# A change to a kernel

A Trainium2 kernel in raw Bass. Each change is traced through the code before it is run; then its result is given, and at the end why.

## The inputs

From the reference program:

~~~python
kernel_name = 'mk_adj_preln_d2_adj_r2_5b7474'
_drawn_inputs = setup_inputs
def setup_inputs(seed: int=0):
    np.random.seed(seed)
    _w = jnp.asarray
    def _rec_inputs():
        import jax
        import jax.numpy as jnp
        _gk = jax.random.key(seed)
        x = -0.000929 + 1 * jax.random.normal(jax.random.fold_in(_gk, 1), (4096, 128), jnp.float32)
        _w = (1.0 + jnp.arange(4096, dtype=jnp.float32)) ** (-0.5)
        _w = _w / _w.mean()
        _pij = jnp.clip(0.000976562 * _w[:, None] * _w[None, :], 0.0, 1.0)
        _a = jax.random.uniform(jax.random.fold_in(_gk, 2), (4096, 4096)) < _pij
        adj = _a.astype(jnp.int32)
        return (x, adj)
    x, adj = _rec_inputs()
    def _L0_gnn_setup():
        import jax, jax.numpy as jnp
        import numpy as np
        NEG_INF = -9000000000000000.0
        ALPHA = 0.2
        key = jax.random.key(seed)
        k1, k2, k3, k4 = jax.random.split(key, 4)
        N, F_IN, H, D = (4096, 128, 4, 32)
        h = jax.random.normal(k1, (N, F_IN), dtype=jnp.float32)
        adj = jax.random.randint(k2, (N, N), 0, 2, dtype=jnp.int32)
        W = jax.random.normal(k3, (F_IN, H * D), dtype=jnp.float32) * (1.0 / np.sqrt(F_IN))
        a = jax.random.normal(k4, (1, H, 2 * D), dtype=jnp.float32)
        return {'h': h, 'adj': adj, 'W': W, 'a': a}
    _L0_gnn_all = _L0_gnn_setup()
    _L0_gnn_in = {k: v for k, v in _L0_gnn_all.items() if k in ('W', 'a')}
    del _L0_gnn_all
    def _L1_gnn_setup():
        import jax, jax.numpy as jnp
        import numpy as np
        from jax import lax
        N = 4096
        D = 128
        CHUNK = 128
        key = jax.random.key(seed)
        k1, k2 = jax.random.split(key)
        x = jax.random.normal(k1, (N, D), dtype=jnp.float32)
        adj = jax.random.randint(k2, (N, N), 0, 2, dtype=jnp.int32)
        return {'x': x, 'adj': adj}
    _L1_gnn_all = _L1_gnn_setup()
    _L1_gnn_in = {k: v for k, v in _L1_gnn_all.items() if k in ()}
    del _L1_gnn_all
    return {'x': x, 'adj': adj, 'L0_gnn_W': _L0_gnn_in['W'], 'L0_gnn_a': _L0_gnn_in['a']}
def setup_inputs(seed=0):
    import zlib
    import numpy as np
    out = dict(_drawn_inputs(seed))
    spreads = {}
    factors = {}
    for name, (base, spread) in spreads.items():
        noise = np.random.default_rng([zlib.crc32(name.encode()), seed]).standard_normal(out[name].shape)
        drawn = base * np.exp(spread * noise) if base else spread * noise
        out[name] = jnp.asarray(drawn.astype(out[name].dtype))
    for name, factor in factors.items():
        out[name] = (out[name] * factor).astype(out[name].dtype)
    return out
~~~

## The kernel

This version passes the check below. Parts that the changes do not touch are left out, as marked.

~~~python
import itertools
from contextlib import ExitStack
import concourse.bass as bass
from concourse import mybir
F32 = mybir.dt.float32
I32 = mybir.dt.int32
I16 = mybir.dt.int16
BF16 = mybir.dt.bfloat16
F16 = mybir.dt.float16
ALU = mybir.AluOpType
ACT = mybir.ActivationFunctionType
AX = mybir.AxisListType.X
P = 128
# ... lines 14 to 17 left out
    def __init__(self, eng, sem, base=0):
        self.eng, self.sem, self.base, self.n = eng, sem, base, 0
# ... lines 20 to 23 left out
def general_path(nc, x, adj, W, a, out):
    N, D = x.shape
    H = a.shape[1]
    HD = a.shape[2] // 2
    T = N // P
    TG = 4
    NGRP = T // TG
    WX = D + 2 * H
    x_v = x.rearrange("(t p) d -> p t d", p=P)
    out_v = out.rearrange("(t p) d -> p t d", p=P)
    with ExitStack() as top:
        def sb(name, shape, dt=F32):
            return top.enter_context(nc.sbuf_tensor(name, shape, dt))
        ps = top.enter_context(nc.psum_tensor("ps", [P, 8, 512], F32))
        ident = sb("ident", [P, P])
# ... lines 39 to 48 left out
        adjt = sb("adjt", [P, N], I32)
# ... lines 50 to 56 left out
        hp = sb("hp", [P, D])
        pooled = sb("pooled", [P, 8])
        def layernorm(tag, load_x):
            with ExitStack() as ctx:
                def sem(name):
                    return ctx.enter_context(nc.semaphore(f"{tag}_{name}"))
# ... lines 63 to 65 left out
                tr_done = sem("tr_done"); hT_ready = sem("hT_ready")
# ... lines 67 to 69 left out
                def _(sp):
# ... lines 71 to 75 left out
                def _(pool):
# ... lines 77 to 81 left out
                G = 8
                NC_ = T // G
                @block.vector
                def _(dve):
# ... lines 86 to 114 left out
                def _(act):
# ... lines 116 to 135 left out
                def _(pe):
# ... lines 137 to 162 left out
        def dense_attention():
            with ExitStack() as ctx:
                def sem(name):
                    return ctx.enter_context(nc.semaphore(f"g0_{name}"))
                adj_in = sem("adj_in"); x_in = sem("x_in"); chain = sem("chain"); e_ready = sem("e_ready"); p_ready = sem("p_ready")
# ... lines 168 to 173 left out
                def _(sp):
# ... lines 175 to 178 left out
                def _(dve):
                    nc.vector.memset(hp[:, :], 0.0).then_inc(tile_done, 1)
                    dve.wait_ge(tile_done, 1)
                    with dve.Fori(0, T) as t:
# ... lines 183 to 198 left out
                        nc.vector.tensor_scalar(u[:, 0:D], hp[:, :], 0.0, None, ALU.min).then_inc(elu_in, 1)
# ... lines 200 to 204 left out
                        nc.vector.tensor_scalar(xt, hp[:, :], 1.0, None, ALU.mult).then_inc(tile_done, 1)
                        dve.wait_ge(tile_done, t + 2)
                @block.scalar
                def _(act):
# ... lines 209 to 220 left out
                def _(pe):
# ... lines 222 to 243 left out
        def dense_max():
            with ExitStack() as ctx:
                def sem(name):
                    return ctx.enter_context(nc.semaphore(f"g1_{name}"))
                NB = 4
                mask_in = [sem(f"mask_in{b}") for b in range(NB)]
                row_done = sem("row_done"); copied = sem("copied"); tr_done = sem("tr_done"); summed = sem("summed"); out_done = sem("out_done")
# ... lines 251 to 253 left out
                def _(sp):
                    with sp.Fori(0, N // NB) as i:
                        for b in range(NB):
                            sp.wait_ge(copied, i * NB + NB)
                            sp.dma_start(tb[:, b, :].bitcast(I32), adj[bass.ds(i * NB + b, 1), :].broadcast_to([P, N])).then_inc(mask_in[b], 16)
                    sp.wait_ge(summed, T)
                    sp.dma_start(out_v, hn[:, :, :]).then_inc(out_done, 16)
                    sp.wait_ge(out_done, 16)
                @block.vector
                def _(dve):
                    nc.vector.memset(pooled[:, 0:NB], 0.0).then_inc(copied, NB)
                    dve.wait_ge(copied, NB)
                    with dve.Fori(0, N // NB) as i:
                        for b in range(NB):
                            dve.wait_ge(mask_in[b], i * 16 + 16)
                            nc.vector.memset(pooled[:, NB:NB + 1], 0.0)
                            nc.vector.tensor_tensor_reduce(out=u[:, :], in0=hT[:, :], in1=tb[:, b, :].bitcast(I32), scale=1.0, scalar=0.0,
                                                           op0=ALU.mult, op1=ALU.max, accum_out=pooled[:, b:b + 1]).then_inc(row_done, 1)
                            dve.wait_ge(row_done, i * NB + b + 1)
                        nc.vector.tensor_scalar(outT[:, bass.ds(i * NB, NB)], pooled[:, 0:NB], 1.0, None, ALU.mult).then_inc(copied, NB)
                        dve.wait_ge(copied, i * NB + 2 * NB)
                    for t in range(T):
                        dve.wait_ge(tr_done, t + 1)
                        nc.vector.tensor_tensor(hn[:, t, :], ps[:, t % 4, 0:D], xs[:, t, :], ALU.add).then_inc(summed, 1)
                @block.tensor
                def _(pe):
                    pe.wait_ge(copied, N + NB)
                    for t in range(T):
                        if t >= 4:
                            pe.wait_ge(summed, t - 3)
                        nc.tensor.transpose(ps[:, t % 4, 0:P], outT[:, t * P:(t + 1) * P], ident[:, :]).then_inc(tr_done, 1)
        layernorm("ln0", True)
# ... lines 286 to 307 stand in the diff
        return 16
    return 8 if unit[3] == 8 * unit[4] else unit[3]
BITS = 8
BIG = 1e30
WORD = 2.0 ** -25
class Plan:
    def __init__(self, tiles):
        self.batches = edge_batches(tiles)
        self.units = [u for b in self.batches for u in b]
        self.n, self.nb = len(self.units), len(self.batches)
        self.unit0, self.size, self.at, self.block0, self.free_after = [], [], [], [], []
        self.off = []
        self.unit_block0 = []
        n = un = 0
        for k, batch in enumerate(self.batches):
            size = sum(u[5] for u in batch)
# ... lines 324 to 329 left out
            self.unit_block0 += [n + o for o in offs]
            n += size
        users = [[0, 1]] + [[k] for k in range(2, self.nb)]
        room = [max(sum(self.size[k] for k in u) for u in users[s::3]) for s in range(3)]
        for i, user in enumerate(users):
            at = sum(room[:i % 3])
            for k in user:
# ... lines 337 to 343 stand in the diff
            for u in batch:
                self.word_at.append(at)
                at += 8 * u[4]
            self.word_room = max(self.word_room, at)
        self.blocks = n
        self.last = [max(i for i in range(self.n) if self.units[i][0] == t) for t in range(tiles)]
        self.batch_of_unit = [k for k, b in enumerate(self.batches) for _ in b]
# ... lines 351 to 360 left out
    def tiles(self, k):
        return sorted({u[0] for j in self.whole(k) for u in self.batches[j]})
def edge_path(nc, x, adj, W, a, out, top, missed):
    N, D = x.shape
    H = a.shape[1]
    HD = a.shape[2] // 2
    T = N // P
    WX = D + 2 * H
    C = N // BITS
    plan = Plan(T)
    RING = plan.ring
    NV, NB, NBT = plan.n, plan.blocks, plan.nb
    MAXB = max(g[5] for g in plan.units)
    NA = 6
    wh_table = nc.dram_tensor("wh_table", [N, WX], F32).ap()
    h1_table = nc.dram_tensor("h1_table", [N, D], F32).ap()
    def sb(name, shape, dt=F32):
        return top.enter_context(nc.sbuf_tensor(name, shape, dt))
    ps = top.enter_context(nc.psum_tensor("psf", [P, 8, 512], F32))
    ident = sb("identf", [P, P])
    identb = sb("identb", [P, P], BF16)
    iota = sb("iota", [P, P], I16)
    xs = sb("xsf", [P, T, D])
    idx = sb("idx", [P, NB], I32)
    meta = sb("meta", [P, NB, 3])
    kq = sb("kq", [P, NB])
    last_q = sb("last_q", [P, NB])
    keep = sb("keep", [P, NB], BF16)
# ... lines 389 to 394 stand in the diff
            return ctx.enter_context(nc.sbuf_tensor(name, shape, dt))
        def sem(name):
            return ctx.enter_context(nc.semaphore(name))
        U = max(len(b) for b in plan.batches)
        XW = max(len(b) * (plan.wide(k) + plan.third(k, H)) for k, b in enumerate(plan.batches))
        SK = max(sum(u[5] for u in b) * b[0][3] for b in plan.batches)
# ... lines 401 to 404 left out
        G = sbl("G", [P, RING, WX])
# ... lines 406 to 431 left out
        part = sbl("part", [P, max(len(b) * b[0][4] for b in plan.batches)])
# ... lines 433 to 441 left out
        assert max(b[0][3] for b in plan.batches[2:]) <= HALO and SCANNED * H <= P
# ... lines 443 to 460 left out
        ag = sbl("ag", [P, 2, U, D + H])
        den = sbl("den", [P, U, H])
        hp = sbl("hp_f", [P, U, D])
# ... lines 464 to 472 left out
        half = sbl("half", [P, T])
# ... lines 474 to 478 left out
        adj_in = [sem(f"adj_in{b}") for b in range(NA)]
        packed, words_used, words_summed = sem("packed"), sem("words_used"), sem("words_summed")
# ... lines 481 to 487 left out
        x_ready, off_done, r_ready, xb_ready = sem("x_ready"), sem("off_done"), sem("r_ready"), sem("xb_ready")
        mid_ready, near_ready = sem("mid_ready"), sem("near_ready")
        none_ready, dnone_ready = sem("none_ready"), sem("dnone_ready")
        sel_read, sel_done, oqt_done, oq_ready, idx_ready = sem("sel_read"), sem("sel_done"), sem("oqt_done"), sem("oq_ready"), sem("idx_ready")
        gathered = [sem(f"gathered{b}") for b in range(2)]
        e2_ready, rowe_done, max_ready, mback_done = sem("e2_ready"), sem("rowe_done"), sem("max_ready"), sem("mback_done")
        lr_ready, lines_done, ends_ready, mline_ready, mline_done = (sem("lr_ready"), sem("lines_done"), sem("ends_ready"),
                                                                     sem("mline_ready"), sem("mline_done"))
        d_ready, p_ready, g_ready, agg_done = sem("d_ready"), sem("p_ready"), sem("g_ready"), sem("agg_done")
        ag_ready = sem("ag_ready")
# ... lines 498 to 504 stand in the diff
        for k in range(NBT):
            oq_n.append(oq_n[-1] + -(-plan.size[k] // 8) + (k >= 2))
        gat_need, tot = [], [0, 0]
        for k in range(NBT):
            tot[k % 2] += 16 * plan.size[k]
            gat_need.append(tot[k % 2])
        NWH = sum(len(tile_rows(wh_table, t, t + 4)) for t in range(0, T, 4))
        POINTS = 4
# ... lines 513 to 519 stand in the diff
                return plan.last[0] + 1
            part = (TAKE[k] * (j + 1) // POINTS if k else TAKE[0] if j >= 0 else 0) if k < len(TAKE) else 0
            tiles = sum(TAKE[:k]) + part
            return plan.last[min(tiles, T - 1)] + 1
# ... lines 524 to 527 left out
        assert all(taken(k, POINTS - 1) >= plan.unit0[k + 1] + len(plan.batches[k + 1]) for k in range(NBT - 1))
        @block.sync
        def _(sp):
            sp.dma_start(wx[:, 0:D], W).then_inc(w_in, 16)
            sp.dma_start(abc[:, :], a.rearrange("o h k -> o (h k)").broadcast_to([P, 2 * D])).then_inc(w_in, 16)
            def load_adj(m):
# ... lines 534 to 541 stand in the diff
                if c in (1, 2):
# ... lines 543 to 548 stand in the diff
            for f, (lo, hi) in enumerate(FLAGS):
                sp.wait_ge(keep_copied, f + 1)
                sp.dma_start(keep_table[lo:hi, :], keepT[0:hi - lo, f, :]).then_inc(keep_stored, 16)
                sp.wait_ge(keep_stored, 16 * (f + 1))
                for c in range(lo, hi, 30):
                    d = min(c + 30, hi)
                    sp.dma_start(flags[:, c * P:d * P], line[:, c * P:d * P].broadcast_to([P, (d - c) * P])).then_inc(flags_in, 16)
                    loads += 1
            sp.wait_ge(flags_in, 16 * loads)
        @block.gpsimd
        def _(pool):
# ... lines 560 to 563 left out
            nc.gpsimd.memset(half[:, :], -0.5).then_inc(consts, 1)
# ... lines 565 to 568 left out
            nc.gpsimd.tensor_scalar(cnum[:, :], cnum[:, :], 2.0 ** -12, None, ALU.mult).then_inc(consts, 1)
# ... lines 570 to 580 left out
            nc.gpsimd.memset(avg[:, :], 1.0 / N).then_inc(consts, 1)
# ... lines 582 to 587 left out
            for c in range(4):
# ... lines 589 to 593 left out
                nc.gpsimd.tensor_tensor(rstd[:, g], veps[:, g], half[:, g], ALU.pow).then_inc(rstd0_ready, 1)
            for g in range(1, T // 4):
                pool.wait_ge(whx_ready, 4 * g + 4)
                nc.gpsimd.tensor_tensor(whsum, whx[:, 0:4, 0:D] if g == 1 else whsum, whx[:, 4 * g:4 * g + 4, 0:D], ALU.add
# ... lines 598 to 627 stand in the diff
                act.wait_ge(words_used, plan.last[t] + 1)
                nc.scalar.activation(ps[:, t % 2, :], ps[:, t % 2, :], ACT.Copy, accum_out=sums[:, t:t + 1]).then_inc(words_summed, 1)
            def wh_out(g):
                act.wait_ge(mm0_done, g + 1)
# ... lines 632 to 637 left out
            def store_wh(g):
                act.wait_ge(whx_ready, 4 * g + 4)
                for ts, rows in tile_rows(wh_table, 4 * g, 4 * g + 4):
                    act.dma_start(rows, whx[:, ts, :]).then_inc(wh_stored, 16)
# ... lines 642 to 659 left out
            def diagonals(k):
                tl = plan.tiles(k)
                if tl:
                    act.wait_ge(none_ready, k)
                    if k > 1:
                        act.wait_ge(agg_done, tl[0])
# ... lines 666 to 693 left out
            def exponentials(k):
                for j in plan.whole(k):
                    act.wait_ge(d_ready, j + 1)
                    bl = slice(plan.at[j], plan.at[j] + plan.size[j])
                    nc.scalar.activation(G[:, bl, D:D + H], dq[:, bl, :], ACT.Exp).then_inc(p_ready, 1)
            def elus(k):
                tl = plan.tiles(k)
# ... lines 701 to 708 stand in the diff
                    nc.scalar.copy(ag[:, k % 2, j, :], ps[:, 6 + t % 2, 0:D + H]).then_inc(ag_ready, 1)
            def h1_out(f):
                tl = plan.tiles(f)
# ... lines 712 to 722 stand in the diff
                                act.wait_ge(above_mean, j + 1)
                                nc.scalar.activation(rows_h[:, j, :], rows_h[:, j, :], ACT.Copy, scale=rstd[:, t:t + 1]).then_inc(last_h1_ready, 1)
                        else:
                            nc.scalar.activation(rows_h[:, j, :], xs[:, t, :], ACT.Relu, bias=bias[:, t:t + 1],
                                                 scale=rstd[:, t:t + 1]).then_inc(h1_ready, 1)
                    if f == NBT - 1:
# ... lines 729 to 736 stand in the diff
                    f = k - NBT + 1
                    act.wait_ge(keep_turned, f + 1)
                    nb = FLAGS[f][1] - FLAGS[f][0]
                    nc.scalar.copy(keepT[0:nb, f, :], ps[0:nb, 0, :].bitcast(BF16)[:, f * P:(f + 1) * P]).then_inc(keep_copied, 1)
                if k < NBT:
                    distances(k)
                elus(k - 3)
# ... lines 744 to 747 left out
                    one_hots(k)
                sum_words_to(words_done(k, 1))
                if k == 1:
                    act.wait_ge(wh_stored, 16 * NWH)
# ... lines 752 to 773 stand in the diff
                if t >= 2:
                    pe.wait_ge(words_summed, t - 1)
                o = ps[:, t % 2, :]
                for k in range(BITS):
                    m = 2 * t + k // 4
                    if k % 4 == 0:
                        pe.wait_ge(adj_in[m % NA], 16 * (m // NA + 1))
                    bits = adjt[:, m % NA, (k % 4) * C:(k % 4 + 1) * C].bitcast(F16).rearrange("p (c h) -> p c h", h=2)[:, :, 0]
                    nc.tensor.matmul(o, packw[:, k, :], bits, start=(k == 0), stop=False)
                nc.tensor.matmul(o, ones_b[:, :], cnum[:, :], start=False, stop=True).then_inc(packed, 1)
# ... lines 784 to 821 left out
            def offsets(k):
# ... lines 823 to 827 left out
                nc.tensor.matmul(ps[:, 2, 512 - nu:512], tri[:, :], Xk[:, :, K + 1], start=True, stop=True).then_inc(off_done, 1)
            def max_back(k):
                if 2 <= k < NBT:
                    R = plan.size[k] * H
                    pe.wait_ge(mline_ready, k - 1)
                    nc.tensor.transpose(ps[:, 4, 3 * P:3 * P + R], mline[0:R, HALO:HALO + P], ident[0:R, 0:R]).then_inc(mline_done, 1)
# ... lines 834 to 844 left out
            def select(k):
# ... lines 846 to 863 left out
                last.then_inc(sel_done, 1)
# ... lines 865 to 887 left out
            def score_lines(k):
                S = plan.size[k]
                pe.wait_ge(lr_ready, k - 1)
                to_lines(ps[0:S * H, 4, 0:3 * P], ee[:, k % 2, :, :], S, ident).then_inc(lines_done, 1)
            def scores_by_row(j):
# ... lines 893 to 897 left out
                for u, unit in enumerate(plan.batches[j]):
                    for b in range(unit[5]):
                        o = plan.off[j][u] + b
# ... lines 901 to 911 stand in the diff
                    blocks = [plan.at[j] + plan.off[j][u] + b for j in plan.whole(k)
                              for u, unit in enumerate(plan.batches[j]) if unit[0] == t for b in range(unit[5])]
                    for n, b in enumerate(blocks):
                        nc.tensor.matmul(ps[:, 6 + t % 2, 0:D + H], OQ[:, b, :], G[:, b, 0:D + H], start=(n == 0), stop=False)
                    if t == 0:
                        pe.wait_ge(mean_split, 1)
                    pe.wait_ge(dnone_ready, t + 1)
                    for h in range(3):
                        last = nc.tensor.matmul(ps[:, 6 + t % 2, 0:D + H], dnone[:, t - tl[0], :], mwh3[:, h, :], start=False, stop=(h == 2))
                    last.then_inc(agg_done, 1)
            def turn_flags(f):
                lo, hi = FLAGS[f]
                pe.wait_ge(keep_ready, f + 1)
                pe.wait_ge(words_summed, T - 1)
                nc.tensor.transpose(ps[0:hi - lo, 0, :].bitcast(BF16)[:, f * P:(f + 1) * P], keep[:, lo:hi], identb[:, :]).then_inc(keep_turned, 1)
            for k in range(NBT + 2):
# ... lines 928 to 936 left out
                    turn(k)
                if k == 0:
                    means()
# ... lines 940 to 950 stand in the diff
                        end_lines(k)
                    pack_to(words_free(k, 2))
                    if k + 1 < NBT:
# ... lines 954 to 957 left out
        def _(dve):
# ... lines 959 to 967 left out
            def apart(ins):
                n = mark(ins)
                yield
                need(n)
            def together(*stages):
                stages = list(stages)
                while stages:
                    stages = [st for st in stages if next(st, True) is None]
# ... lines 976 to 978 left out
            for k in range(BITS):
                V.tensor_scalar(packw[:, k, :], ident[:, :], float(1 << (8 + k)), None, ALU.mult).then_inc(packw_ready, 1)
            V.tensor_copy(identb[:, :], ident[:, :]).then_inc(packw_ready, 1)
# ... lines 982 to 991 left out
            for c in range(4):
                dve.wait_ge(x_in[c], 16 * len(tile_rows(x, c * T // 4, (c + 1) * T // 4)))
                ts = range(c * T // 4, (c + 1) * T // 4)
# ... lines 995 to 1007 left out
            def take_words(k, j):
                for v in range(0 if k < 0 else taken(k, j - 1), taken(k, j)):
                    t, r, F, _, GR, _ = plan.units[v]
                    b = plan.batch_of_unit[v]
                    at = plan.word_at[v]
                    dve.wait_ge(packed, t + 1)
# ... lines 1014 to 1119 left out
            def edges(k):
# ... lines 1121 to 1169 left out
                V.scalar_tensor_tensor(out=idx[:, bl], in0=jq[:, 1, 0:S].bitcast(I32), scalar=float((127 + 9) * C),
                                       in1=jq[:, 2, 0:S], op0=ALU.max, op1=ALU.add).then_inc(idx_ready, 1)
# ... lines 1172 to 1177 left out
            def scores(k):
                K, S = plan.batches[k][0][3], plan.size[k]
                at = slice(plan.at[k], plan.at[k] + S)
                dve.wait_ge(gathered[k % 2], gat_need[k])
                if k >= 2:
                    ek = ee[:, k % 2, 1:1 + S, :]
                    yield from apart(V.tensor_tensor(ek, sq[:, at, :], G[:, at, D:D + H], ALU.add))
                    V.scalar_tensor_tensor(out=ek, in0=ek, scalar=ALPHA, in1=ek, op0=ALU.mult, op1=ALU.max).then_inc(lr_ready, 1)
# ... lines 1186 to 1192 left out
            def maxima(k):
# ... lines 1194 to 1198 left out
                if k >= 2:
                    R = plan.size[k] * H
                    dve.wait_ge(oq_ready, oq_n[k + 1])
                    dve.wait_ge(lines_done, k - 1)
# ... lines 1203 to 1226 left out
            def less_max(k):
                if k >= 2:
                    S = plan.size[k]
                    at = slice(plan.at[k], plan.at[k] + S)
                    dve.wait_ge(mline_done, k - 1)
# ... lines 1232 to 1235 left out
                n0 = 0
# ... lines 1237 to 1249 left out
            def weigh(k):
                for j in plan.whole(k):
                    dve.wait_ge(p_ready, j + 1)
                    for u, unit in enumerate(plan.batches[j]):
                        at = plan.at[j] + plan.off[j][u]
                        bl = slice(at, at + unit[5])
                        g = G[:, bl, 0:D].rearrange("p b (h d) -> p b h d", h=H)
                        last = V.tensor_tensor(g, g, G[:, bl, D:D + H].rearrange("p b (h o) -> p b h o", o=1).broadcast_to(
                            [P, unit[5], H, HD]), ALU.mult)
# ... lines 1259 to 1281 stand in the diff
                tl = plan.tiles(k)
                nt = len(tl)
                g = slice(tl[0], tl[-1] + 1)
                dve.wait_ge(ex_ready, k)
                line = lambda ap: ap.rearrange("p t d -> p (t d)")
                yield from apart(V.scalar_tensor_tensor(out=line(xs[:, g, :]), in0=line(ex[:, 0:nt, :]), scalar=1.0,
                                                        in1=line(xs[:, g, :]), op0=ALU.min, op1=ALU.add))
                for t in tl:
                    n = mark(V.bn_stats(stats[:, t % 8, :], xs[:, t, :]))
                yield
                need(n)
                for t in tl:
                    n = mark(V.bn_aggr(agg[:, t, :], stats[:, t % 8, :]))
                yield
                need(n)
                V.tensor_scalar(veps[:, g], agg[:, g, 1], EPS, None, ALU.add).then_inc(var1_ready, 1)
                V.tensor_scalar(bias[:, g], agg[:, g, 0], -1.0, None, ALU.mult).then_inc(var1_ready, 1)
# ... lines 1299 to 1313 left out
            def when(there, stage, k):
                return [stage(k)] if there else []
            take_words(-1, POINTS - 1)
            for k in range(NBT + 3):
                new = k < NBT
# ... lines 1319 to 1331 stand in the diff
                    split_scores()
                together(*when(new, rows_of_edges, k), *when(0 <= k - 2 < NBT, distances_to_max, k - 2))
                take_words(k, 0)
                together(*when(plan.tiles(k - 3), finish_rest, k - 3))
                take_words(k, 1)
                if k == 2:
                    split_mean()
                together(*when(plan.whole(k - 2), weigh, k - 2))
                together(*when(new, edges, k))
                if 2 <= k < NBT:
                    line_ends(k)
                if k in (NBT - 3, NBT - 1):
                    lo, hi = FLAGS[0 if k == NBT - 3 else 1]
                    V.tensor_scalar(keep[:, lo:hi], kq[:, lo:hi], 0.0, None, ALU.is_gt).then_inc(keep_ready, 1)
                take_words(k, 2)
                take_words(k, 3)
                together(*when(k + 1 < NBT, extract, k + 1))
# ... lines 1349 to 1355 left out
            for j, t in enumerate(tl[len(tl) // 2:], len(tl) // 2):
                V.tensor_scalar(last_h1[:, j, :], last_h1[:, j, :], rstd[:, t:t + 1], None, ALU.mult).then_inc(last_h1_ready, 1)
# ... lines 1358 to 1366 left out
            step(V.tensor_scalar(totals[:, 1:2], totals[:, 1:2], 1.0 / C, None, ALU.mult))
# ... lines 1368 to 1370 left out
    def edge_max():
      with ExitStack() as ctx:
        def sbl(name, shape, dt=F32):
# ... lines 1374 to 1387 stand in the diff
        onesf = sbl("onesf", [P, P])
        S = sbl("S", [P, 3, Q * P])
        Sb = sbl("Sb", [P, 3, Q * P])
        OL = sbl("OL", [P, 3, Q, P])
        pl = sbl("pl", [P, 1, P])
        found = [sem(f"g1_in{b}") for b in range(NG)]
        ones_ready, tr_done = sem("ones_ready"), sem("tr_done")
        scan_done, back_done, sb_ready, ol_ready, pool_done, pool_used, out_ready, stored, miss_done, mchain = (
            sem("scan_done"), sem("back_done"), sem("sb_ready"), sem("ol_ready"), sem("pool_done"), sem("pool_used"),
            sem("out_ready"), sem("stored"), sem("miss_done"), sem("mchain"))
# ... lines 1398 to 1414 stand in the diff
                act.wait_ge(back_done, g + 1)
                if g >= 3:
                    act.wait_ge(pool_done, ends_to(sum(GROUPS[g - 3]) - 1))
                nc.scalar.copy(Sb[:, g % 3, 0:w * P], ps[:, BACK[g % 3], 0:w * P]).then_inc(sb_ready, 1)
        @block.tensor
        def _(pe):
            pe.wait_ge(ones_ready, 1)
            nc.tensor.matmul(ps[:, 6, 0:3], onesf[:, :], missed[:, 0:3], start=True, stop=True).then_inc(miss_done, 1)
# ... lines 1423 to 1433 stand in the diff
                    pe.wait_ge(scan_done, g + 1)
                    if g >= 3:
                        pe.wait_ge(sb_ready, g - 2)
                    for q in range(w):
                        last = nc.tensor.transpose(ps[:, BACK[g % 3], q * P:(q + 1) * P], S[:, g % 3, q * P:(q + 1) * P], ident[:, :])
# ... lines 1439 to 1453 left out
        def _(dve):
# ... lines 1455 to 1481 left out
            for step in range(len(GROUPS) + 2):
                if step < len(GROUPS):
                    g, (n0, w) = step, GROUPS[step]
                    dve.wait_ge(tr_done, g + 1)
# ... lines 1486 to 1492 left out
                    if g >= 3:
                        dve.wait_ge(pool_done, ends_to(sum(GROUPS[g - 3]) - 1))
# ... lines 1495 to 1498 left out
                if step >= 2:
                    n0, w = GROUPS[step - 2]
                    for m in range(n0, n0 + w):
# ... lines 1502 to 1504 left out
        def _(sp):
            for t in range(T):
                sp.wait_ge(pool_used, plan.last[t] + 1)
# ... lines 1508 to 1514 stand in the diff
def gnn_kernel(nc, x, adj, W, a, out):
    with ExitStack() as kept:
        missed = kept.enter_context(nc.sbuf_tensor("missed", [P, 4], F32))
        with ExitStack() as top:
            edge_path(nc, x, adj, W, a, out, top, missed)
        gap = nc.values_load(missed[0:1, 3:4].bitcast(I32), min_val=0, max_val=1 << 24)
# ... lines 1521 to 1524 left out
def kernel(**inputs):
# ... lines 1526 to 1531 left out
    for name in _INS:
        a = _np.ascontiguousarray(inputs[name])
        arrays[f"in_{name}_dram"] = a
        args.append(nc.dram_tensor(f"in_{name}_dram", a.shape, _mybir.dt.from_np(a.dtype), kind="ExternalInput").ap())
    for i, (shape, dtype) in enumerate(_OUTS):
        dt = _mybir.dt.from_np(_np.dtype(dtype))
        args.append(nc.dram_tensor(f"out_{i}_dram", shape, dt, kind="ExternalOutput").ap())
# ... lines 1539 to 1542 left out
~~~

## The check

Each version is built for the chip and then run in the instruction-level simulator with its race detector on. The run must end, and the outputs must be finite and agree with the reference within bounds. A version can fail by a data race, a semaphore race, a deadlock, NaN or inf, wrong values, a read of memory that it has not written, or a refusal by the build. The simulator fills memory that was never written with NaN and refuses most reads of bytes that still belong to an earlier tile.

## Change 1, to the kernel above

~~~diff
--- before.py
+++ after.py
@@ -286,22 +286,32 @@
         dense_attention()
         layernorm("ln1", False)
         dense_max()
-ROW_GROUPS = [(0, 4, False), (4, 10, True), (10, 32, True)]
+FAR = 10 * P
+STRIPS = 8
+RESIDUES = [(16, 0, 4), (24, 4, 2), (28, 6, 2)]
 def tile_rows(table, t0, t1):
     pieces = []
-    for a, b, strided in ROW_GROUPS:
+    def piece(a, b, rows):
         lo, hi = max(a, t0), min(b, t1)
         if lo < hi:
-            rows = table[a * P:b * P, :].rearrange("(p g) d -> p g d" if strided else "(g p) d -> p g d", p=P)
-            pieces.append((slice(lo, hi), rows[:, lo - a:hi - a, :]))
+            pieces.append((slice(lo, hi), rows(lo - a, hi - a)))
+    piece(0, 4, lambda i, j: table[0:4 * P, :].rearrange("(g p) d -> p g d", p=P)[:, i:j, :])
+    piece(4, 10, lambda i, j: table[4 * P:FAR, :].rearrange("(p g) d -> p g d", p=P)[:, i:j, :])
+    far = table[FAR:, :].rearrange("(u r) d -> u r d", r=88)
+    rest = far[:, 64:88, :].rearrange("u (v g) d -> u v g d", v=4)
+    piece(10, 16, lambda i, j: rest[:, :, i:j, :])
+    for first, c, width in RESIDUES:
+        for half in range(2):
+            ranks = far[:, 0:64, :].rearrange("u (v h c) d -> u v h c d", v=4, h=2)[:, :, half, c:c + width, :]
+            piece(first + half * width, first + (half + 1) * width, lambda i, j, ranks=ranks: ranks[:, :, i:j, :])
     return pieces
 def edge_batches(tiles):
     blocks = {1: 11, 2: 8, 3: 7}
     def unit(t):
         b = blocks.get(t, 5 if t < 10 else 3)
         return (t, 0, 1, 24 if t < 4 else 16, 8 if t < 4 else 4 if t < 10 else 2, b)
-    hubs = [(0, r, 8, 32, 4, 3) for r in range(8)]
-    cuts = [1, 2, 4, 7, 10, 16, 22, 28, tiles]
+    hubs = [(0, r, STRIPS, 32, 4, 3) for r in range(STRIPS)]
+    cuts = [1, 2, 4, 7, 10, 16, 20, 24, 28, tiles]
     return [hubs[0:4], hubs[4:8]] + [[unit(t) for t in range(a, b)] for a, b in zip(cuts, cuts[1:])]
 def sublist(unit):
     if unit[2] > 1:
@@ -337,7 +347,7 @@
                 self.at.append(at)
                 at += self.size[k]
                 self.free_after.append(users[i - 3][-1] if i >= 3 else -1)
-        self.ring = sum(room)
+        self.ring = max(sum(room), 60)
         self.word_at, self.word_room = [], 0
         for k, batch in enumerate(self.batches):
             at = 0 if k == self.nb - 1 else self.word_room
@@ -389,6 +399,11 @@
     adjt = sb("adjf", [P, NA, N // 2], I32)
     flags = adjt[:, :, :].rearrange("p a n -> p (a n)").bitcast(BF16)[:, 0:NB * P]
     keep_table = nc.dram_tensor("keep_table", [NB, P], BF16).ap()
+    EARLY = [plan.unit_block0[4], plan.unit_block0[6]]
+    Q = 4
+    EG = -(-EARLY[-1] // Q)
+    early = adjt[:, :, :].rearrange("p a n -> p (a n)").bitcast(F32)[:, NB * P // 2:NB * P // 2 + EG * Q * P].rearrange("p (b d) -> p b d", d=P)
+    early_in = [top.enter_context(nc.semaphore(f"early_in{g}")) for g in range(EG)]
     def edge_attention():
       with ExitStack() as ctx:
         def sbl(name, shape, dt=F32):
@@ -498,7 +513,8 @@
         keep_ready, keep_turned, keep_copied, keep_stored, flags_in = (sem("keep_ready"), sem("keep_turned"), sem("keep_copied"),
                                                                        sem("keep_stored"), sem("flags_in"))
         hp_ready, ex_ready, var1_ready, rstd1_ready = sem("hp_ready"), sem("ex_ready"), sem("var1_ready"), sem("rstd1_ready")
-        h1_ready, h1_stored = sem("h1_ready"), sem("h1_stored")
+        h1_ready, h1_stored, h1_late = sem("h1_ready"), sem("h1_stored"), [sem("h1_late0"), sem("h1_late1")]
+        filled = sem("filled")
         above_mean, last_h1_ready = sem("above_mean"), sem("last_h1_ready")
         block = ctx.enter_context(nc.Block("edges0"))
         oq_n = [0]
@@ -513,7 +529,12 @@
         FLAGS = [(0, plan.block0[NBT - 2]), (plan.block0[NBT - 2], NB)]
         POOL_LN = T // 8 - 1
         NCONST = 1 + BITS + 8 + 1
-        TAKE = [1, 4, 4, 3, 3, 4, 4, 4]
+        def h1_pieces(f):
+            return tile_rows(h1_table, plan.tiles(f)[0], plan.tiles(f)[-1] + 1) if plan.tiles(f) else []
+        LATE = plan.tiles(NBT - 2)[0]
+        NFILL = 16 * len(tile_rows(x, LATE, T))
+        h1_count = lambda f: 16 * sum(len(h1_pieces(j)) for j in range(1, f + 1))
+        TAKE = [1, 4, 4, 3, 3, 4, 4, 3, 3]
         TAKE += [T - 1 - sum(TAKE)]
         def taken(k, j):
             if k < 0:
@@ -534,8 +555,8 @@
                 if m >= NA:
                     sp.wait_ge(packed, (m - NA) // 2 + 1)
                 t, c = m // 2, (m % 2) * (N // 2)
-                (_, rows), = tile_rows(adj, t, t + 1)
-                sp.dma_start(adjt[:, m % NA, :], rows[:, 0, c:c + N // 2]).then_inc(adj_in[m % NA], 16)
+                (_, rows), = tile_rows(adj[:, c:c + N // 2], t, t + 1)
+                sp.dma_start(adjt[:, m % NA, :], rows).then_inc(adj_in[m % NA], 16)
             for c in range(4):
                 for ts, rows in tile_rows(x, c * T // 4, (c + 1) * T // 4):
                     sp.dma_start(xs[:, ts, :], rows).then_inc(x_in[c], 16)
@@ -543,6 +564,8 @@
                     load_adj(c - 1)
             for m in range(2, 2 * T):
                 load_adj(m)
+            for (_, to), (_, rows) in zip(tile_rows(h1_table, LATE, T), tile_rows(x, LATE, T)):
+                sp.dma_start(to, rows).then_inc(filled, 16)
             sp.wait_ge(packed, T)
             line = keep_table.rearrange("(o n) e -> o (n e)", o=1)
             loads = 0
@@ -598,30 +621,46 @@
                                         ).then_inc(summed, 1)
                 pool.wait_ge(summed, g)
             pool.wait_ge(wh_stored, 16 * NWH)
-            for k in range(NBT + 3):
-                tl = plan.tiles(k - 3)
+            def roots(f):
+                tl = plan.tiles(f)
                 if tl:
-                    pool.wait_ge(var1_ready, 2 * (k - 3))
+                    pool.wait_ge(var1_ready, 2 * f)
                     g = slice(tl[0], tl[-1] + 1)
                     ch.step(nc.gpsimd.tensor_tensor(rstd[:, g], veps[:, g], half[:, g], ALU.pow))
                     nc.gpsimd.tensor_tensor(bias[:, g], bias[:, g], rstd[:, g], ALU.mult).then_inc(rstd1_ready, 1)
-                if k < NBT:
-                    pool.wait_ge(idx_ready, k + 1)
-                    if plan.free_after[k] >= 0:
-                        pool.wait_ge(agg_done, plan.tiles(plan.free_after[k])[-1] + 1)
-                    for b in range(plan.size[k]):
-                        n = plan.block0[k] + b
-                        if b == 8 and k == 1 or b == 9 and k == 2 or b == 7 and 2 < k < NBT - 1:
-                            pool.wait_ge(off_done, k + 2)
-                        if b == 7 and k == NBT - 1:
-                            pool.wait_ge(lines_done, k - 2)
-                        if b == 12 and 2 < k < NBT - 1:
-                            pool.wait_ge(sel_done, k + 2)
-                        if b == 12 and k == NBT - 1:
-                            pool.wait_ge(mline_done, k - 2)
-                        pool.indirect_dma_start(G[:, plan.at[k] + b, :], None, wh_table,
-                                                bass.IndirectOffsetOnAxis(ap=idx[:, n:n + 1], axis=0)
-                                                ).then_inc(gathered[k % 2], 16)
+            for k in range(NBT):
+                roots(k - 3)
+                pool.wait_ge(idx_ready, k + 1)
+                if plan.free_after[k] >= 0:
+                    pool.wait_ge(agg_done, plan.tiles(plan.free_after[k])[-1] + 1)
+                few = plan.size[k] <= 12
+                for b in range(plan.size[k]):
+                    n = plan.block0[k] + b
+                    if b == 8 and k == 1 or b == 9 and k == 2 or b == (5 if few else 7) and 2 < k < NBT - 1:
+                        pool.wait_ge(off_done, k + 2)
+                    if b == 5 and k == NBT - 1:
+                        pool.wait_ge(lines_done, k - 2)
+                    if b == (9 if few else 12) and 2 < k < NBT - 1:
+                        pool.wait_ge(sel_done, k + 2)
+                    if b == 8 and k == NBT - 1:
+                        roots(NBT - 3)
+                    pool.indirect_dma_start(G[:, plan.at[k] + b, :], None, wh_table,
+                                            bass.IndirectOffsetOnAxis(ap=idx[:, n:n + 1], axis=0)
+                                            ).then_inc(gathered[k % 2], 16)
+            def early_lines(lo, hi):
+                for n in range(lo, hi):
+                    pool.indirect_dma_start(early[:, n, :], None, h1_table,
+                                            bass.IndirectOffsetOnAxis(ap=idx[:, n:n + 1], axis=0)).then_inc(early_in[n // Q], 16)
+            pool.wait_ge(packed, T)
+            pool.wait_ge(filled, NFILL)
+            pool.wait_ge(h1_stored, h1_count(NBT - 3))
+            early_lines(0, 4)
+            roots(NBT - 2)
+            early_lines(4, EARLY[0])
+            pool.wait_ge(h1_late[0], 16 * len(h1_pieces(NBT - 2)))
+            early_lines(EARLY[0], EARLY[1] - 4)
+            roots(NBT - 1)
+            early_lines(EARLY[1] - 4, EARLY[1])
         @block.scalar
         def _(act):
             def sum_words(t):
@@ -701,8 +740,8 @@
                 if tl:
                     act.wait_ge(hp_ready, k)
                     nc.scalar.activation(ex[:, 0:len(tl), :], hp[:, 0:len(tl), :], ACT.Exp).then_inc(ex_ready, 1)
-            def sums_out(k, part=slice(None)):
-                for j, t in list(enumerate(plan.tiles(k)))[part]:
+            def sums_out(k):
+                for j, t in enumerate(plan.tiles(k)):
                     act.wait_ge(agg_done, t + 1)
                     if k - 2 >= 1:
                         act.wait_ge(hp_ready, k - 2)
@@ -712,11 +751,14 @@
                 if tl:
                     act.wait_ge(rstd1_ready, f)
                     if f == NBT - 1:
+                        act.wait_ge(filled, NFILL)
                         rows_h = E2[:, 0:len(tl) * D].rearrange("p (t d) -> p t d", d=D)
                     else:
                         rows_h = h1b[:, 0:len(tl), :]
+                        if tl[0] >= LATE:
+                            act.wait_ge(filled, NFILL)
                         if f >= 2:
-                            act.wait_ge(h1_stored, 16 * (f - 1))
+                            act.wait_ge(h1_stored, h1_count(f - 1))
                     for j, t in enumerate(tl):
                         if f == NBT - 1:
                             if j < len(tl) // 2:
@@ -729,8 +771,9 @@
                         act.wait_ge(last_h1_ready, len(tl))
                     else:
                         act.wait_ge(h1_ready, tl[-1] + 1)
-                    (_, rows), = tile_rows(h1_table, tl[0], tl[-1] + 1)
-                    act.dma_start(rows, rows_h).then_inc(h1_stored, 16)
+                    stored = h1_stored if f <= NBT - 3 else h1_late[f - (NBT - 2)]
+                    for ts, rows in h1_pieces(f):
+                        act.dma_start(rows, rows_h[:, ts.start - tl[0]:ts.stop - tl[0], :]).then_inc(stored, 16)
             sum_words_to(words_done(-1, POINTS - 1))
             for k in range(NBT + 1):
                 if k in (NBT - 1, NBT):
@@ -752,22 +795,23 @@
                     act.wait_ge(mean_done, 1)
                     nc.scalar.copy(mwh[:, 0:D], ps[:, 7, 0:D]).then_inc(mean_ready, 1)
                 sum_words_to(words_done(k, 2))
+                if k == NBT:
+                    h1_out(k - 3)
                 sums_out(k - 2)
                 if k < NBT:
                     stops_out(k)
                 sum_words_to(words_done(k, 3))
                 if k < NBT:
                     h1_out(k - 3)
+            elus(NBT - 2)
             exponentials(NBT - 1)
             diagonals(NBT - 1)
-            sums_out(NBT - 1, slice(0, 2))
-            elus(NBT - 2)
-            sums_out(NBT - 1, slice(2, None))
-            h1_out(NBT - 3)
+            h1_out(NBT - 2)
+            sums_out(NBT - 1)
             elus(NBT - 1)
-            h1_out(NBT - 2)
             h1_out(NBT - 1)
-            act.wait_ge(h1_stored, 16 * (NBT - 1))
+            for f in (NBT - 2, NBT - 1):
+                act.wait_ge(h1_late[f - (NBT - 2)], 16 * len(h1_pieces(f)))
         @block.tensor
         def _(pe):
             def pack(t):
@@ -901,11 +945,11 @@
                         last = nc.tensor.matmul(ps[:, 4, u * Kj * H:(u + 1) * Kj * H], OQ[:, plan.at[j] + o, :],
                                                 E2[:, o * Kj * H:(o + 1) * Kj * H], start=(b == 0), stop=(b == unit[5] - 1))
                 last.then_inc(rowe_done, 1)
-            def aggregate(k, part=slice(None)):
+            def aggregate(k):
                 tl = plan.tiles(k)
                 if tl:
                     pe.wait_ge(oq_ready, oq_n[k] + -(-plan.size[k] // 8))
-                for t in tl[part]:
+                for t in tl:
                     pe.wait_ge(g_ready, t + 1)
                     if t >= 2:
                         pe.wait_ge(ag_ready, t - 1)
@@ -940,11 +984,9 @@
                 pack_to(words_free(k, 0))
                 pack_to(words_free(k, 1))
                 if k == NBT:
-                    aggregate(k - 2, slice(0, 3))
+                    aggregate(k - 2)
                     scores_by_row(k - 1)
-                    aggregate(k - 2, slice(3, 5))
                     max_back(k - 1)
-                    aggregate(k - 2, slice(5, None))
                 else:
                     aggregate(k - 2)
                     if k < NBT:
@@ -1259,23 +1301,19 @@
                         if k > 1 or (j == 1 and u == len(plan.batches[1]) - 1):
                             last.then_inc(g_ready, 1)
                         yield
-            def finish(k, lo=0, hi=None):
+            def finish(k):
                 tl = plan.tiles(k)
-                hi = hi or len(tl)
-                nt = hi - lo
-                g = slice(tl[lo], tl[hi - 1] + 1)
-                sums_k, hp_k = ag[:, k % 2, lo:hi, :], hp[:, lo:hi, :]
-                dve.wait_ge(ag_ready, tl[hi - 1] + 1)
-                yield from apart(V.reciprocal(den[:, lo:hi, :], sums_k[:, :, D:D + H]))
-                scaled = V.tensor_tensor(hp_k.rearrange("p t (h d) -> p t h d", h=H),
-                                         sums_k[:, :, 0:D].rearrange("p t (h d) -> p t h d", h=H),
-                                         den[:, lo:hi, :].rearrange("p t (h o) -> p t h o", o=1).broadcast_to([P, nt, H, HD]),
-                                         ALU.mult)
-                if hi == len(tl):
-                    scaled.then_inc(hp_ready, 1)
-                    dve.wait_ge(hp_ready, k)
-                else:
-                    yield from apart(scaled)
+                nt = len(tl)
+                g = slice(tl[0], tl[-1] + 1)
+                sums_k, hp_k = ag[:, k % 2, 0:nt, :], hp[:, 0:nt, :]
+                dve.wait_ge(ag_ready, tl[-1] + 1)
+                yield from apart(V.reciprocal(den[:, 0:nt, :], sums_k[:, :, D:D + H]))
+                V.tensor_tensor(hp_k.rearrange("p t (h d) -> p t h d", h=H),
+                                sums_k[:, :, 0:D].rearrange("p t (h d) -> p t h d", h=H),
+                                den[:, 0:nt, :].rearrange("p t (h o) -> p t h o", o=1).broadcast_to([P, nt, H, HD]),
+                                ALU.mult).then_inc(hp_ready, 1)
+                yield
+                dve.wait_ge(hp_ready, k)
                 yield from apart(V.scalar_tensor_tensor(out=xs[:, g, :].rearrange("p t d -> p (t d)"), in0=hp_k.rearrange("p t d -> p (t d)"), scalar=0.0,
                                                         in1=xs[:, g, :].rearrange("p t d -> p (t d)"), op0=ALU.max, op1=ALU.add))
             def finish_rest(k):
@@ -1319,13 +1357,9 @@
                 if k == 0:
                     together(extract(0))
                 if k > NBT:
-                    together(*when(k - 2 < NBT, maxima, k - 2))
-                    if k == NBT + 1:
-                        together(finish(k - 3, 0, 3))
+                    together(*when(k - 2 < NBT, maxima, k - 2), finish(k - 3))
                     together(*when(k - 2 < NBT, less_max, k - 2))
-                    together(*when(k - 2 < NBT, weigh, k - 2))
-                    together(finish(k - 3, 3 if k == NBT + 1 else 0))
-                    together(finish_rest(k - 3))
+                    together(finish_rest(k - 3), *when(k - 2 < NBT, weigh, k - 2))
                     continue
                 together(*when(plan.tiles(k - 3), finish, k - 3))
                 if k == 0:
@@ -1374,14 +1408,12 @@
             return ctx.enter_context(nc.sbuf_tensor(name, shape, dt))
         def sem(name):
             return ctx.enter_context(nc.semaphore(name))
-        Q = 4
         NG = 6
-        NEAR = 3
         BACK = (3, 4, 7)
         SIZES = [Q] * ((NB - 6) // Q) + [Q // 2] * ((NB - 2 - (NB - 6) // Q * Q) // 2)
         SIZES += [1] * (NB - sum(SIZES))
         GROUPS = [(sum(SIZES[:g]), w) for g, w in enumerate(SIZES)]
-        assert sum(SIZES) == NB and max(SIZES) == Q and NEAR <= NG
+        assert sum(SIZES) == NB and max(SIZES) == Q and SIZES[0:EG] == [Q] * EG
         GROUP_OF = [g for g, w in enumerate(SIZES) for _ in range(w)]
         rows_out = sbl("rows_out", [P, T, D])
         G1 = sbl("G1", [P, NG, Q, P])
@@ -1398,17 +1430,23 @@
         block = ctx.enter_context(nc.Block("edges1"))
         LASTB = {plan.unit_block0[i] + plan.units[i][5] - 1: i for i in range(NV)}
         FIRSTB = {plan.unit_block0[i]: i for i in range(NV)}
+        def line_of(g, q):
+            return early[:, g * Q + q, :] if g < EG else G1[:, (g - EG) % NG, q, :]
+        def line_in(g):
+            return early_in[g] if g < EG else found[(g - EG) % NG]
+        def lines_in(g):
+            return 16 * (SIZES[g] if g < EG else sum(SIZES[EG + (g - EG) % NG:g + 1:NG]))
         ENDS = sorted(set(LASTB) | {n0 + w - 1 for n0, w in GROUPS})
         ends_to = lambda m: ENDS.index(m) + 1
         UNIT_OF = [max(v for v in range(NV) if plan.unit_block0[v] <= m) for m in range(NB)]
         @block.gpsimd
         def _(pool):
             for g, (n0, w) in enumerate(GROUPS):
-                if g >= NEAR:
-                    pool.wait_ge(tr_done, g - NEAR + 1)
-                for q in range(w):
-                    pool.indirect_dma_start(G1[:, g % NG, q, :], None, h1_table,
-                                            bass.IndirectOffsetOnAxis(ap=idx[:, n0 + q:n0 + q + 1], axis=0)).then_inc(found[g % NG], 16)
+                if g >= EG + NG:
+                    pool.wait_ge(tr_done, g - NG + 1)
+                for q in range(max(0, EARLY[-1] - n0), w):
+                    pool.indirect_dma_start(line_of(g, q), None, h1_table,
+                                            bass.IndirectOffsetOnAxis(ap=idx[:, n0 + q:n0 + q + 1], axis=0)).then_inc(line_in(g), 16)
         @block.scalar
         def _(act):
             for g, (n0, w) in enumerate(GROUPS):
@@ -1423,11 +1461,11 @@
             for step in range(len(GROUPS) + 2):
                 if step < len(GROUPS):
                     g, (n0, w) = step, GROUPS[step]
-                    pe.wait_ge(found[g % NG], 16 * sum(SIZES[g % NG:g + 1:NG]))
+                    pe.wait_ge(line_in(g), lines_in(g))
                     if g >= 3:
                         pe.wait_ge(scan_done, g - 2)
                     for q in range(w):
-                        last = nc.tensor.transpose(ps[:, g % 3, q * P:(q + 1) * P], G1[:, g % NG, q, :], ident[:, :])
+                        last = nc.tensor.transpose(ps[:, g % 3, q * P:(q + 1) * P], line_of(g, q), ident[:, :])
                     last.then_inc(tr_done, 1)
                 if 0 <= step - 1 < len(GROUPS):
                     g, (n0, w) = step - 1, GROUPS[step - 1]
@@ -1508,7 +1546,7 @@
                 if t == 0:
                     sp.wait_ge(out_ready, 1)
                 (_, rows), = tile_rows(out, t, t + 1)
-                sp.dma_start(rows[:, 0, :], rows_out[:, t, :]).then_inc(stored, 16)
+                sp.dma_start(rows, rows_out[:, t, :]).then_inc(stored, 16)
             sp.wait_ge(stored, 16 * T)
     edge_attention()
     edge_max()
~~~

### Trace

1. Hunks in order.
 - `tile_rows`: new row-to-tile map. Tiles 0-3 and 4-9 stay; 10-15, 16-23, 24-27 and 28-31 become 4-D access patterns over `far`.
 - `cuts`: tiles 16-31 go in four batches of four.
 - `ring`: floor of 60.
 - `early`, `early_in`: a view in the tail of `adjf`, with EG semaphores.
 - `h1_late`, `filled`, `h1_pieces`, `LATE`, `TAKE`: bookkeeping.
 - Sync: `load_adj` slicing, and a DRAM-to-DRAM fill of `h1_table`.
 - Pool: `roots`, new pacing, early gathers.
 - Scalar: order of `h1_out`, `elus`, `sums_out`.
 - Tensor: `aggregate` whole again.
 - Vector: `finish` whole, tail reordered.
 - `edge_max`: `line_of`, `line_in`, `lines_in`, slot waits; output store shape.

2. Row map. FAR = 1280, leaving 2816 = 32·88 rows. `rest` is 24 = 4·6 rows per u, giving tiles 10-15. The 64 others split as v=4, h=2, c=8. RESIDUES give 16-19 and 20-23 (c 0-3), 24-25 and 26-27 (c 4-5), 28-29 and 30-31 (c 6-7). Every row occurs once; u·4+v gives 128 partitions. Since 1280 and 88 are multiples of 8, c is the row number mod 8. The lambda binds `ranks` by default argument, so the loop cannot change it.

3. Operand shapes: `sp.dma_start(adjt[:, m % NA, :], rows)` pairs [128, 2048] with [128,1,2048] or [32,4,1,2048]; `xs[:, ts, :]` pairs [128,w,128] with [32,4,w,128]. Element counts and order agree. The SBUF side keeps partitions in dim 0, so the Trainium skill's DMA rule on later partition steps is met. Does the builder demand equal shapes? No printed line says; this remains a risk.

4. Plan. Sizes: 12, 12, 11, 15, 15, 15, 18, 12, 12, 12, 12; NB = 146, NBT = 11. Room per slot: max(24,15,12,12)=24, max(11,15,12)=15, max(15,18,12)=18, total 57, raised to 60. The old cuts give 24+18+18 = 60, so G does not grow. The widest batch is still six tiles and 18 blocks. FLAGS[0] is 0 to 122, under 128 partitions for `keepT` rows and the transpose.

5. TAKE = [1,4,4,3,3,4,4,3,3,2], cumulative 1,5,9,12,15,19,23,26,29,31. The assertion needs, for k=0..9, tiles 0,1,3,6,9,15,19,23,27,31. Each is met, the last with equality.

6. Early buffer. `unit_block0` is indexed by unit: units 0-7 are hubs with three blocks each, so EARLY = [12, 18] and EG = 5. `adjf` is 6·2048·4 = 49152 bytes per partition. Flags take 146·128·2 = 37376; early takes 5·4·128·4 = 10240; the end is 47616. It fits and is disjoint from flags. It overlays adj slots 4 and 5: are they still being read? `pool.wait_ge(packed, T)` follows the last packing matmul, which itself waited for every load. That line closes it.

7. Early semaphores. Blocks 0-3, 4-7, 8-11 and 12-15 give 64 each on `early_in[0..3]`; 16 and 17 give 32 on `early_in[4]`. In `edge_max`, `range(max(0, EARLY[-1] - n0), w)` is empty for g=0..3 and is 2,3 for g=4, adding 32. `lines_in` = 64 for all five, always the full total, so no partial increment can satisfy a wait. The semaphores and `idx` belong to `top` and outlive the first block.

8. G1 ring. Group g uses slot (g-5) mod 6. Its predecessor is g-6, whose transpose makes `tr_done` g-5; the wait is `g - NG + 1` = g-5. For g=11: 6, the transpose of group 5. `lines_in(11)` sums SIZES[5] and SIZES[11] = 8 lines, 128. SIZES is 35 fours, two twos, two ones; the last trip g=38 waits for 33, matching group 32. Correct.

9. Which h1 rows do early gathers read while later rows are being written? `early_lines(0,4)` and `(4,12)` wait only for `h1_count(8)` and `filled`. Tiles 24-27 are stored after `roots(9)`, unordered with these gathers. Units 0-3 are hub strips 0-3. If strip r means column mod 8 = r, their rows lie in tiles 0-23. Column k·512+c has the residue of c, and tiles with c 4-7 begin at 24, exactly LATE. Blocks 12-17 are strips 4 and 5, allowed after `h1_late[0]`; blocks 18 and 19 are strip 6 and remain in `edge_max`. The lines of `take_words` that pick the strip are left out, so the residue reading is not proven, but all constants agree with it.

10. Empty index slots: `idx` is max(exponent code, 136·C) + jq2. With the floor, the bit number is most likely 0 and the row below 512, in tiles 0-3. The code making jq2 is left out. Even a stray row of tiles 24-31 is initialised by `filled`, which limits uninitialised reads but would not order a write.

11. Fill against stores: four pieces, NFILL = 64. `h1_out(9)` has `tl[0] >= LATE` and waits for `filled`; `h1_out(10)` waits too. The write order is closed. The fill comes after `load_adj(63)`, which waits only for packed 29, so it does not depend on the stores of `h1_out(9)` and `h1_out(10)`.

12. Store counts: f=1..8 have one piece each, h1_count(8)=128; f=9 and 10 have two, 32 on their own `h1_late`. Reuse of `h1b` by f=9 waits for 128. The last lines wait for both late semaphores, and Pool has waited for `h1_stored` 128, so nothing is left unfinished before `edge_max`.

13. Deadlock at Pool k=10: at b=8 `roots(8)` waits for `var1_ready` 16 before four gathers of batch 10. Does Vector need these gathers first? `finish_rest(8)` is in iteration 11, after `distances_to_max(9)`. `scores` does not appear in the printed middle of the loop. Moreover Pool k=9 waits at b=9 for `sel_done` 11, that is, selection of batch 10, so scores of batch k belong after the row work of iteration k+1, in the left-out tail. `elus(8)` runs early in Scalar iteration 11, so `var1_ready` arrives. No cycle appears.

14. Scalar iteration 11: `h1_out(8)` waits for `rstd1_ready` 8 from that `roots(8)`, then `sums_out(9)` drains PSUM. PE `aggregate(9)` waits for `ag_ready` from these drains. Vector's `weigh(9)` follows `finish_rest(8)`, so all advance. PE then does `scores_by_row(10)`, `max_back(10)`.

15. Tail: `elus(9)` needs `hp_ready` 9 from `finish(9)` in iteration 12; that needs `ag_ready` 28, already issued. `exponentials(10)` needs `less_max(10)`, which needs `max_back(10)`. `h1_out(9)` needs `roots(9)`, which needs `finish_rest(9)`, whose `ex_ready` 9 is given. `sums_out(10)` then lets `finish(10)` run. Pool waits for `h1_late[0]` before `roots(10)`; `h1_out(9)` never waits for `roots(10)`. It ends.

16. Buffer reuse at the tail: `finish(10)` rewrites `hp` after `finish_rest(9)` saw `ex_ready` 9, so the exponential has read it. `elus(10)` rewrites `ex` after `hp_ready` 10, later than `finish_rest(9)`. `sums_out(10)` uses ag half 0, guarded by `hp_ready` 8. Dropping the split loses no wait.

17. Pacing: for k=7..9, `few` puts `off_done` at b=5 and `sel_done` at b=9; the highest targets are 11, reached by batch 10. At k=10 `lines_done` 8 is batch 9. All reachable.

18. No fault is established. The riskiest access is the early gather of blocks 0-11 beside the late stores: `pool.wait_ge(h1_stored, h1_count(NBT - 3))` closes it together with the residue layout. Remaining doubts are a detector that counts the gather as reading the whole table (a data race) and the builder's view of unequal DMA ranks. The forecast is a pass.

Verdict before the run: it passes the check (chance of passing: 71 in 100).

### Result

The version passed the check. It also gave the right result on a Trainium2 chip.

## Why change 1 passed

A near version was refused by the build:

~~~text
AssertionError: indirect_dma_start: the indexed AP [[1024, 512], [1, 128]] (in_ when in_offset is given, out when out_offset is given) must be contiguous. The chip reads each indexed row at base + index * (product of the sizes after the offset axis) and ignores the AP's strides. Index a contiguous view instead, for example flatten the tensor and multiply the indices by the real row stride.
  line 1550, in edge_path: edge_attention()
  line 580, in edge_attention: @block.gpsimd
  line 656, in _: early_lines(0, 4)
  line 651, in early_lines: pool.indirect_dma_start(early[:, n, :], None, h1_strips[strip_of[n]],
~~~

From that version to this one:

~~~diff
--- before.py
+++ after.py
@@ -404,7 +404,4 @@
     EG = -(-EARLY[-1] // Q)
     early = adjt[:, :, :].rearrange("p a n -> p (a n)").bitcast(F32)[:, NB * P // 2:NB * P // 2 + EG * Q * P].rearrange("p (b d) -> p b d", d=P)
-    strip_idx = sb("strip_idx", [P, EARLY[-1]], I32)
-    strip_of = [plan.units[max(v for v in range(NV) if plan.unit_block0[v] <= n)][1] for n in range(EARLY[-1])]
-    h1_strips = h1_table.rearrange("(m c) d -> c m d", c=STRIPS)
     early_in = [top.enter_context(nc.semaphore(f"early_in{g}")) for g in range(EG)]
     def edge_attention():
@@ -518,5 +515,5 @@
         hp_ready, ex_ready, var1_ready, rstd1_ready = sem("hp_ready"), sem("ex_ready"), sem("var1_ready"), sem("rstd1_ready")
         h1_ready, h1_stored, h1_late = sem("h1_ready"), sem("h1_stored"), [sem("h1_late0"), sem("h1_late1")]
-        strips_ready = sem("strips_ready")
+        filled = sem("filled")
         above_mean, last_h1_ready = sem("above_mean"), sem("last_h1_ready")
         block = ctx.enter_context(nc.Block("edges0"))
@@ -535,4 +532,6 @@
         def h1_pieces(f):
             return tile_rows(h1_table, plan.tiles(f)[0], plan.tiles(f)[-1] + 1) if plan.tiles(f) else []
+        LATE = plan.tiles(NBT - 2)[0]
+        NFILL = 16 * len(tile_rows(x, LATE, T))
         h1_count = lambda f: 16 * sum(len(h1_pieces(j)) for j in range(1, f + 1))
         TAKE = [1, 4, 4, 3, 3, 4, 4, 3, 3]
@@ -566,4 +565,6 @@
             for m in range(2, 2 * T):
                 load_adj(m)
+            for (_, to), (_, rows) in zip(tile_rows(h1_table, LATE, T), tile_rows(x, LATE, T)):
+                sp.dma_start(to, rows).then_inc(filled, 16)
             sp.wait_ge(packed, T)
             line = keep_table.rearrange("(o n) e -> o (n e)", o=1)
@@ -649,8 +650,8 @@
             def early_lines(lo, hi):
                 for n in range(lo, hi):
-                    pool.indirect_dma_start(early[:, n, :], None, h1_strips[strip_of[n]],
-                                            bass.IndirectOffsetOnAxis(ap=strip_idx[:, n:n + 1], axis=0)).then_inc(early_in[n // Q], 16)
+                    pool.indirect_dma_start(early[:, n, :], None, h1_table,
+                                            bass.IndirectOffsetOnAxis(ap=idx[:, n:n + 1], axis=0)).then_inc(early_in[n // Q], 16)
             pool.wait_ge(packed, T)
-            pool.wait_ge(strips_ready, 1)
+            pool.wait_ge(filled, NFILL)
             pool.wait_ge(h1_stored, h1_count(NBT - 3))
             early_lines(0, 4)
@@ -751,7 +752,10 @@
                     act.wait_ge(rstd1_ready, f)
                     if f == NBT - 1:
+                        act.wait_ge(filled, NFILL)
                         rows_h = E2[:, 0:len(tl) * D].rearrange("p (t d) -> p t d", d=D)
                     else:
                         rows_h = h1b[:, 0:len(tl), :]
+                        if tl[0] >= LATE:
+                            act.wait_ge(filled, NFILL)
                         if f >= 2:
                             act.wait_ge(h1_stored, h1_count(f - 1))
@@ -1367,7 +1371,4 @@
                 if k == 2:
                     split_mean()
-                if k == 4:
-                    dve.wait_ge(idx_ready, 2)
-                    V.tensor_scalar(strip_idx[:, :], idx[:, 0:EARLY[-1]], 3, None, ALU.logical_shift_right).then_inc(strips_ready, 1)
                 together(*when(plan.whole(k - 2), weigh, k - 2))
                 together(*when(new, edges, k))
~~~

The riskiest new access is the early gather, which reads `h1_table` while rows of tiles 24-31 are still being stored.

The near version indexed a view per strip, `h1_table.rearrange("(m c) d -> c m d", c=STRIPS)`, whose rows step 1024 elements but hold 128. The build refused it: the indexed AP `[[1024, 512], [1, 128]]` "must be contiguous", because the chip takes base + index times the row's size and ignores strides. That rule comes from the message.

This version passes the whole table, `pool.indirect_dma_start(early[:, n, :], None, h1_table,`, with rows packed 128 apart and `idx` as full row numbers.

The gather's operand now spans rows not yet stored, so the sync queue first copies `x` rows over tiles `LATE` to `T`. Pool waits `filled` 64 and the scalar engine waits `filled` before storing them, which orders fill before gather and fill before store.

The rows actually picked are kept clear of late stores by layout. Residues 0-3 lie in tiles 0-23, behind `h1_stored` 128. Residues 4 and 5 reach tiles 24-27, behind `h1_late[0]` 32. The removed `h1_strips` and `strip_idx` lines treat strip r as residue r mod 8; that version was never run, and the lines that pick the strip are left out. What happens without the fill was not run.

The trace in hindsight. The forecast was right. Steps 9 and 11 decided it, on residues and `filled`. Recounted: NB 146, ring 57 raised to 60, `EARLY` 12 and 18, flags 37376 bytes, early end 47616, NFILL 64, `h1_count(8)` 128, last `tr_done` wait 33.

The trace did not ask whether the gather's indexed source was contiguous, the point on which the near version was refused.

Steps 9, 10 and 13 rested on left-out lines or a guess: the strip choice, "most likely 0", and where `scores` runs. The near version's `h1_strips` supports step 9. The pass settles step 3's unequal ranks, and for this run step 13's cycle and step 18's race.

To carry over. When an indirect gather is moved ahead of the last stores of its table, check that the indexed source is contiguous, since the index is scaled by the row's size and not by the AP's stride. Then check which rows each gather can name against the stores still to come, and who first writes the rest.
